# A change to a kernel

A Trainium2 kernel in raw Bass. Each change is traced through the code before it is run; then its result is given, and at the end why.

## The inputs

The reference program's inputs, by name, type and shape:

~~~text
x: float32 [32, 256, 256]
adj: float32 [256, 256]
L0_gnn_weight: float32 [256, 256]
L0_gnn_bias: float32 [256]
L0_ffn_weight: float32 [256, 256]
L1_gnn_Wq: float32 [256, 256]
L1_gnn_Wk: float32 [256, 256]
L1_gnn_Wv: float32 [256, 256]
L1_ffn_W: float32 [7, 160, 160]
L1_ffn_b: float32 [7, 160]
~~~

## The kernel

This version passes the check below. Parts that the changes do not touch are left out, as marked.

~~~python
from contextlib import ExitStack
import concourse.bass as bass
from concourse import mybir
from concourse.alu_op_type import AluOpType as ALU
ACT = mybir.ActivationFunctionType
AX = mybir.AxisListType
F32 = mybir.dt.float32
BF16 = mybir.dt.bfloat16
I32 = mybir.dt.int32
F32R = mybir.dt.float32r
PARTS = ("high", "low")
PRODUCTS = ((0, 0), (0, 1), (1, 0))
P = 128
EPS = 1e-5
FP8_MAX = 448.0
AMAX_FLOOR = 1e-12
MAGIC_SHIFT = float(1 << 20)
MIN_NORMAL = 2.0 ** -6
LEAST_MAGIC = 1.5 * MIN_NORMAL * MAGIC_SHIFT
MOST_MAGIC = 2.0 ** 126
EXPONENT_BITS = 0x7F800000
HALF_BIT = 0x00400000
SIGN_BIT = -(1 << 31)
INT_MAGIC = float(1 << 23)
MARK_COL, MUL_COL, OPCODE_COL = 0, 1, 29
NIBBLES_COL, NIBBLES = 64, 4
OUTPUT_COL, OUTPUT_W = 128, 32
NIB = 16
GE_A, GE_B, GE_OP, GE_RESULT = 0, 1, 30, 2
N_POS_USED = 2
def mlp_columns(layers, ge):
    rem, hid = ge - P, layers - 2
    chunks = P // rem
    widths = {"sq": hid * (2 * P + rem), "rm": hid * chunks * P, "in": N_POS_USED * (P + rem),
              "out_m": rem, "out_r": P, "b_main": layers, "b_rem": layers, "b_out": 1}
    at, start = {}, 0
    for name, width in widths.items():
        at[name] = slice(start, start + width)
        start += width
    return at, start
def adj_ffn_kernel(nc, x, adj, adj_turned, gnn_w, gnn_b, ffn_w, wq, wk, wv_turned, mlp, layers, ge, out):
    B, N, D = x.shape
    LAYERS, GE = layers, ge
    NT = N // P
    DT = D // P
    TILES = B * NT
    UB = 2
    UT = UB * NT
    UNITS = B // UB
    UW = UT * D
    BW = NT * D
    REM = GE - P
    CHUNKS = P // REM
    CW = 512
    SLOTS = CW * CHUNKS // N_POS_USED // P
    GROUP = 16
    GROUPS = TILES // GROUP
    SENT = 2
    HALF = SLOTS // 2
    BLOCKS = TILES // SLOTS
    HID = LAYERS - 2
    RELUS = LAYERS - 1
    NF = NIBBLES + 1
    x_rows = x.rearrange("b (h p) d -> p (b h) d", p=P)
    out_rows = out.rearrange("b (h p) d -> p (b h) d", p=P)
    with ExitStack() as ctx:
        def sb(name, shape, dt=F32):
            return ctx.enter_context(nc.sbuf_tensor(name, shape, dt))
        def sem(name):
            return ctx.enter_context(nc.semaphore(name))
        AHEAD = 3
        PIECES = 4
        x_all = sb("x_all", [P, TILES, D])
        xn_all = sb("xn_all", [P, TILES, D])
# ... lines 75 to 97 left out
        before = sb("before", [P, P])
# ... lines 99 to 117 left out
        shift = sb("shift", [P, 4, UT])
        std = sb("std", [P, 4, UT])
        rstd = sb("rstd", [P, 4, UT])
# ... lines 121 to 132 left out
        psum = ctx.enter_context(nc.psum_tensor("psum", [P, 8, 512], F32))
        bias_bc = q_rows[:, 0:2, :].rearrange("p t d -> p (t d)").bitcast(F32)
        def tiles(buf):
            return buf[:].rearrange("p (t d) -> p t d", d=D)
# ... lines 137 to 161 left out
        def take(n):
            taken[0] += n
            return room[:, taken[0] - n:taken[0]]
# ... lines 165 to 185 left out
        def unit(buf, k):
            return buf[:, bass.ds(UT * k, UT), :] if not isinstance(k, int) else buf[:, UT * k:UT * (k + 1), :]
        def block_of(rows, j):
            return rows[:, :, bass.ds(SLOTS * j, SLOTS)] if not isinstance(j, int) else rows[:, :, SLOTS * j:SLOTS * (j + 1)]
        def half(buf, k, b):
            t = UT * k + NT * b
            return buf[:, bass.ds(t, NT), :] if not isinstance(k, int) else buf[:, t:t + NT, :]
        def half_of(buf, b):
            return buf[:, b * BW:(b + 1) * BW]
        def column(buf, k):
            return buf[:, bass.ds(k, 1)] if not isinstance(k, int) else buf[:, k:k + 1]
        def after(k, first=0):
            return k >= first if isinstance(k, int) else True
# ... lines 199 to 204 left out
        ln_shift = [sem(f"ln{i}_shift") for i in range(4)]
# ... lines 206 to 209 left out
        ln_rows = [sem(f"ln{i}_rows") for i in range(4)]
# ... lines 211 to 227 left out
        hits_ready, codes_ready, base_ready = sem("hits_ready"), sem("codes_ready"), sem("base_ready")
# ... lines 229 to 248 left out
        def rows_of(w):
            return w.rearrange("(t p) d -> p t d", p=P)
        waited = {}
        def stand_alone(engine, name):
            if name not in waited:
                waited[name] = sem(f"waited_{name}")
            engine.sem_inc(waited[name], 1)
        Y, G = (1, 2), (3, 4)
        QT, QK, FFN, VB, REL, XT, ATT, SS = 0, (1, 2), (3, 4), (5, 6), (1, 2), (3, 4), (5, 6), 7
        PREP = 7
        MAIN, RB, LAST, FT = (1, 2, 3, 4), 5, 0, (6, 7)
        COUNTS, ARRIVE, TURN, BACK = 0, 5, (1, 2, 3, 4), (5, 6)
        block = ctx.enter_context(nc.Block())
        @block.sync
        def _(sp):
            for par in range(2):
                sp.dma_start(unit(x_all, par), unit(x_rows, par)).then_inc(x_loaded[par], 16)
            sp.dma_start(wv_raw.rearrange("p (e d) -> p e d", e=DT), rows_of(wv_turned)).then_inc(wv_loaded, 16)
            sp.dma_start(ffn_w_sb[:], rows_of(ffn_w)).then_inc(ffn_loaded, 16)
# ... lines 268 to 270 left out
            with sp.Fori(1, UNITS // 2) as j:
                for par in range(2):
                    sp.wait_ge(x_loaded[par], 16 * j)
                    stand_alone(sp, "sp")
                    sp.dma_start(unit(x_all, 2 * j + par), unit(x_rows, 2 * j + par)).then_inc(x_loaded[par], 16)
            def store(k):
                sp.wait_ge(base_ready, k + 1)
                stand_alone(sp, "sp")
                if after(k, 1):
                    sp.wait_ge(base_left, 16 * k)
                    sp.wait_ge(base_right, 16 * k)
                stand_alone(sp, "sp")
                sp.dma_start(unit(out_rows, k)[:, :, 0:OUTPUT_COL],
                             unit(x_all, k)[:, :, 0:OUTPUT_COL]).then_inc(base_left, 16)
                sp.dma_start(unit(out_rows, k)[:, :, OUTPUT_COL + OUTPUT_W:D],
                             unit(x_all, k)[:, :, OUTPUT_COL + OUTPUT_W:D]).then_inc(base_right, 16)
            store(0)
            with sp.Fori(1, UNITS) as k:
                store(k)
            for h in range(PIECES):
                some = slice(h * TILES // PIECES, (h + 1) * TILES // PIECES)
                sp.wait_ge(final_ready, h + 1)
                sp.dma_start(out_rows[:, some, OUTPUT_COL:OUTPUT_COL + OUTPUT_W],
                             x_all[:, some, OUTPUT_COL:OUTPUT_COL + OUTPUT_W]).then_inc(output_stored, 16)
            sp.wait_ge(base_left, 16 * UNITS)
            sp.wait_ge(base_right, 16 * UNITS)
            sp.wait_ge(output_stored, 16 * PIECES)
        @block.gpsimd
        def _(pool):
# ... lines 300 to 319 left out
            def add_bias(k):
                pool.wait_ge(ln_rows[0], k + 1)
                pool.tensor_tensor(unit(x_all, k), unit(x_all, k),
                                   bias_bc.unsqueeze(1).to_broadcast([P, UT, D]), ALU.add).then_inc(bias_added, 1)
            add_bias(0)
            pool.wait_ge(amax_parts, 1)
# ... lines 326 to 330 left out
            def scale_up(k):
                if after(k, 4):
                    pool.wait_ge(ss_done, k - 3)
                else:
                    pool.wait_ge(exponent_ready, k)
                for b in range(UB):
                    ins = pool.tensor_tensor(tiles(buf_w)[:, NT * b:NT * (b + 1)], half(xn_all, k, b),
                                             fscale_up[:].unsqueeze(1).to_broadcast([P, NT, D]), ALU.mult)
                ins.then_inc(scaled_ready, 1)
            def at_least_normal(k):
                pool.wait_ge(exponent_ready, k + 1)
                stand_alone(pool, "pool")
                for b in range(UB):
                    ins = pool.tensor_scalar(half_of(buf_m, b), half_of(buf_m, b), MOST_MAGIC, LEAST_MAGIC, ALU.min, ALU.max)
                ins.then_inc(magic_ready, 1)
            def rounded(k):
                pool.wait_ge(summed_ready, k + 1)
                if after(k, 1):
                    pool.wait_ge(q_turned, k)
                for b in range(UB):
                    ins = pool.tensor_tensor(q_rows[:, NT * b:NT * (b + 1), :].rearrange("p t d -> p (t d)"),
                                             half_of(buf_t, b), half_of(buf_m, b), ALU.subtract)
                ins.then_inc(q_ready, 1)
            def add_rows(k):
                pool.wait_ge(ln_rows[3], k + 1)
                for b in range(UB):
                    ins = pool.tensor_tensor(half(x_all, k, b), half(x_all, k, b), half(xn_all, k, b), ALU.add)
                ins.then_inc(base_ready, 1)
            def pair_squares(k):
                for b in range(UB):
                    pool.wait_ge(sq_ready, UB * k + b + 1)
                    pool.tensor_tensor(rel_sq[:, b, 0], rel_sq[:, b, 0], rel_sq[:, b, 1], ALU.add).then_inc(sq_paired, 1)
            def low_relations(k):
                for b in range(UB):
                    pool.wait_ge(rel_high, UB * k + b + 1)
                    if after(k, 1):
                        pool.wait_ge(att_done, UB * k)
                    for m in range(NT):
                        ins = pool.tensor_tensor(rel_t[1][:, b, m], rel_32[:, b, m], rel_t[0][:, b, m].bitcast(F32),
                                                 ALU.subtract)
                    ins.then_inc(rel_low, 1)
            at_least_normal(AHEAD - 1)
            rounded(AHEAD - 1)
            def phase_b(k, final=None):
                more = final is None or final + AHEAD < UNITS
                if more:
                    scale_up(k + AHEAD)
                if after(k, 2):
                    add_rows(k - 2)
                if more:
                    at_least_normal(k + AHEAD)
                low_relations(k)
                pair_squares(k)
                if more:
                    rounded(k + AHEAD)
            phase_b(0)
            phase_b(1)
            with pool.Fori(2, UNITS - AHEAD) as k:
                phase_b(k)
            for k in range(UNITS - AHEAD, UNITS):
                phase_b(k, final=k)
            add_rows(UNITS - 2)
            add_rows(UNITS - 1)
            pool.wait_ge(counted, 1)
            pool.partition_all_reduce(most[:], pos[:, TILES - 1:TILES], P, bass.bass_isa.ReduceOp.max).then_inc(most_ready, 1)
            pool.wait_ge(feats_step, 3)
            pool.memset(results, 0.0)
            pool.memset(result, 0.0)
            pool.memset(f_rows, 0.0).then_inc(zeroed, 1)
        @block.scalar
        def _(act):
            act.dma_start(adj_t[:], rows_of(adj_turned)).then_inc(adj_loaded, 16)
            act.dma_start(gnn_w_sb[:], rows_of(gnn_w)).then_inc(gnn_loaded, 16)
            act.dma_start(bias_bc, gnn_b.partition_broadcast(P)).then_inc(gnn_loaded, 16)
            def root(n, k, src=None):
                act.wait_ge(ln_moments[n], k + 1)
                act.activation(std[:, n], mv[:, :, 1], ACT.Sqrt, bias=eps[:, 0:1]).then_inc(ln_std[n], 1)
            def spread(n, k):
                act.wait_ge(ln_moments[n], k + 1)
                stand_alone(act, "act")
                for i in range(UT):
                    ins = act.activation(xn_all[:, UT * k + i, :], x_all[:, UT * k + i, :], ACT.Square,
                                         bias=nmean[:, i:i + 1], accum_out=squares[:, i:i + 1])
                ins.then_inc(ln_squares[n], 1)
                act.wait_ge(ln_squares[n], k + 1)
                act.activation(std[:, n], squares[:], ACT.Sqrt, scale=1.0 / D, bias=eps[:, 0:1]).then_inc(ln_std[n], 1)
            def scale_rows(n, k):
                act.wait_ge(ln_shift[n], k + 1)
                stand_alone(act, "act")
                for i in range(UT):
                    ins = act.activation(xn_all[:, UT * k + i, :], x_all[:, UT * k + i, :], ACT.Identity,
                                         scale=rstd[:, n, i:i + 1], bias=shift[:, n, i:i + 1])
                ins.then_inc(ln_rows[n], 1)
            act.wait_ge(consts_ready, 1)
            root(0, 0)
            def move_y(k, par, b):
                act.wait_ge(y_done, UB * k + b + 1)
                act.copy(y_t[par][:, b].rearrange("p e n -> p (e n)"), psum[:, Y[b], :]).then_inc(y_moved, 1)
            def phase_a(k, par, final=None):
                nxt2 = final is None or final + 2 < UNITS
                nxt3 = final is None or final + 3 < UNITS
                if final == UNITS - 1:
                    root(1, k)
                    return
                if nxt2:
                    move_y(k + 2, par, 0)
                spread(1, k)
                if nxt3:
                    root(0, k + 3)
                if nxt2:
                    move_y(k + 2, par, 1)
                scale_rows(1, k)
            root(0, 1)
            for b in range(UB):
                move_y(0, 0, b)
            root(0, 2)
            for b in range(UB):
                move_y(1, 1, b)
            act.wait_ge(wv_loaded, 16)
            act.copy(wv_t[0][:].rearrange("p e d -> p (e d)"), wv_raw).then_inc(weights_high, 1)
            phase_a(0, 0)
            with act.Fori(0, UNITS // 2 - 2) as j:
                phase_a(2 * j + 1, 1)
                phase_a(2 * j + 2, 0)
            for k in range(UNITS - 3, UNITS):
                phase_a(k, k % 2, final=k)
            act.wait_ge(prep_done, 1)
            act.copy(qk_w[0][:].rearrange("p e d -> p (e d)"), psum[:, PREP, :]).then_inc(weights_high, 1)
            def scale_up(k):
                if k:
                    act.wait_ge(exponent_ready, k)
                act.activation(buf_w[:], unit(xn_all, k).rearrange("p t d -> p (t d)"), ACT.Copy,
                               scale=fscale_up[:, 0:1]).then_inc(scaled_ready, 1)
            def rows_b(k):
                act.wait_ge(ln_shift[2], k)
                stand_alone(act, "act")
                for i in range(UT):
                    ins = act.activation(xn_b[:, i, :], x_all[:, UT * k + i, :], ACT.Identity,
                                         scale=rstd[:, 2, i:i + 1], bias=shift[:, 2, i:i + 1])
                ins.then_inc(ln_rows[2], 1)
            def move_q(k):
                act.wait_ge(q_turned, k + 1)
                act.copy(q_t[:].rearrange("p b e n -> p (b e n)"), psum[:, QT, :].bitcast(BF16)).then_inc(q_t_ready, 1)
            def move_xt(k):
                for b in range(UB):
                    act.wait_ge(xt_turned, UB * k + b + 1)
                    act.copy(xn_t[0][:, :, b, :], psum[:, XT[b], :].rearrange("p (e n) -> p e n", e=DT)).then_inc(xt_moved, 1)
            def move_qk(k, e):
                act.wait_ge(qk_done, DT * k + e + 1)
                act.copy(qk_t[0][:, e].rearrange("p b n -> p (b n)"), psum[:, QK[e], :]).then_inc(qk_moved, 1)
            def move_v(k, b):
                act.wait_ge(v_done, UB * k + b + 1)
                act.copy(v_sb[0][:, b].rearrange("p m d -> p (m d)"), psum[:, VB[b], :]).then_inc(v_moved, 1)
            def high_relations(k):
                for b in range(UB):
                    act.wait_ge(rel_masked, UB * k + b + 1)
                    act.copy(rel_t[0][:, b], rel_32[:, b]).then_inc(rel_high, 1)
            def square_relations(k, scaled_later):
                if scaled_later:
                    act.wait_ge(exponent_ready, k + AHEAD + 1)
                for b in range(UB):
                    act.activation(rel_sq[:, b], rel_32[:, b], ACT.Square).then_inc(sq_ready, 1)
            def root_norm(k):
                act.wait_ge(ss_done, k + 1)
                act.activation(std[:, 0], psum[:, SS, 0:UT], ACT.Sqrt).then_inc(norm_ready, 1)
            act.wait_ge(scales_ready, 1)
            scale_up(0)
            scale_up(1)
            move_q(0)
            scale_up(2)
            root(2, 0)
            move_xt(0)
            move_q(1)
            def phase_b(k, final=None):
                nxt = final is None or final + 1 < UNITS
                nxt2 = final is None or final + 2 < UNITS
                if nxt and after(k, 1):
                    rows_b(k + 1)
                move_qk(k, 0)
                move_qk(k, 1)
                if not after(k, 1):
                    root(2, k + 1)
                    rows_b(k + 1)
                if nxt2:
                    move_q(k + 2)
                if after(k, 1):
                    spread(3, k - 1)
                move_v(k, 0)
                high_relations(k)
                move_v(k, 1)
                if nxt:
                    move_xt(k + 1)
                square_relations(k, final is None or final + AHEAD < UNITS)
                if after(k, 1):
                    scale_rows(3, k - 1)
                if nxt2:
                    root(2, k + 2)
                root_norm(k)
            phase_b(0)
            with act.Fori(1, UNITS - AHEAD) as k:
                phase_b(k)
            for k in range(UNITS - AHEAD, UNITS):
                phase_b(k, final=k)
            root(3, UNITS - 1)
            act.wait_ge(mlp_loaded, 16)
            def relu(dst, src, bias, s):
                act.activation(dst, src, ACT.Relu, bias=bias).then_inc(s, 1)
            def high_layer(l):
                act.copy(mm_parts[l % 2][0], w_mm[:, l, :])
                act.copy(rm_parts[l % 2][0], w_rm[:, l]).then_inc(layer_high, 1)
            def mlp_block(j):
                if after(j, 1):
                    for l in (0, 1):
                        high_layer(l)
                for h in range(2):
                    act.wait_ge(f_turned, 2 * j + h + 1)
                    act.copy(f_t[:, h, :], psum[:, FT[h], :]).then_inc(f_t_ready, 1)
                for l in range(RELUS):
                    act.wait_ge(rem_done, RELUS * j + l + 1)
                    relu(hid_r[l % 2], psum[:, RB, :], b_rem[:, l:l + 1], hid_r_ready)
                    if l < HID:
                        act.wait_ge(hid_r_ready, RELUS * j + l + 1)
                        act.copy(hid_r_parts[l % 2][0], hid_r[l % 2]).then_inc(hid_r_high, 1)
                    for c in range(CHUNKS):
                        if c % 2 == 0:
                            act.wait_ge(main_done[c], RELUS * j + l + 1)
                            relu(hid[c], psum[:, MAIN[c], :], b_main[:, l:l + 1], hid_ready[c])
                        if l < HID:
                            act.wait_ge(hid_ready[c], RELUS * j + l + 1)
                            act.copy(hid_parts[c][0], hid[c]).then_inc(hid_high[c], 1)
                    if 1 <= l < HID - 1:
                        high_layer(l + 1)
                act.wait_ge(last_done, j + 1)
                act.activation(last_sb, psum[:, LAST, :], ACT.Identity, bias=b_out[:, 0:1]).then_inc(last_ready, 1)
            def move_part(g, which):
                act.wait_ge(part_turned, g + 1)
                if after(g, 2):
                    act.wait_ge(sent_back, g)
                act.copy(to_part_t[which].rearrange("p s q -> p (s q)"),
                         psum[:, TURN[0]:TURN[-1] + 1, :].rearrange("p b c -> p (b c)")).then_inc(part_moved, 1)
# ... lines 571 to 573 left out
            for h in range(2):
                some = range(h * GROUP // 2, (h + 1) * GROUP // 2)
                for i in some:
                    ins = act.activation(to_part[:, i, :], iota_p[:], ACT.Abs, scale=-1.0, bias=place[:, 0, i:i + 1])
                ins.then_inc(part_distance, 1)
                act.wait_ge(part_distance, h + 1)
                part = to_part[:, some[0]:some[-1] + 1]
                act.activation(part, part, ACT.Relu, scale=-1.0, bias=ones[:, 0:1]).then_inc(part_onehots, 1)
            move_part(0, 0)
            mlp_block(0)
# ... lines 584 to 596 left out
        def _(pe):
            pe.wait_ge(adj_loaded, 16)
            pe.wait_ge(gnn_loaded, 32)
            def y_part(k, par):
                pe.wait_ge(ln_rows[0], k + 1)
                for b in range(UB):
                    if after(k, 1):
                        pe.wait_ge(y_moved, UB * (k - 1) + b + 1)
                    for e in range(DT):
                        for m in range(NT):
                            mm = pe.matmul(psum[:, Y[b], e * N:(e + 1) * N],
                                           xn_a[par][:, b * NT + m, e * P:(e + 1) * P], adj_t[:, m, :],
                                           start=m == 0, stop=m == NT - 1)
                    mm.then_inc(y_done, 1)
            def gnn_part(k, par):
                for b in range(UB):
                    pe.wait_ge(y_moved, UB * k + b + 1)
                    if after(k, 1):
                        pe.wait_ge(x1_added, UB * (k - 1) + b + 1)
                    for h in range(NT):
                        for e in range(DT):
                            mm = pe.matmul(psum[:, G[b], h * D:(h + 1) * D],
                                           y_t[par][:, b, e, h * P:(h + 1) * P], gnn_w_sb[:, e, :],
                                           start=e == 0, stop=e == DT - 1)
                    mm.then_inc(gnn_done, 1)
# ... lines 622 to 635 left out
            def turn_q(k):
                pe.wait_ge(q_ready, k + 1)
                if after(k, 1):
                    pe.wait_ge(q_t_ready, k)
                bank = psum[:, QT, :].bitcast(BF16)
                for b in range(UB):
                    for e in range(DT):
                        for m in range(NT):
                            at = ((b * DT + e) * NT + m) * P
                            mm = pe.transpose(bank[:, at:at + P], q_rows[:, b * NT + m, e * P:(e + 1) * P], ident_bf[:])
                mm.then_inc(q_turned, 1)
            def ffn(k):
                pe.wait_ge(q_t_ready, k + 1)
                for b in range(UB):
                    if after(k, 2):
                        pe.wait_ge(xt_low, UB * (k - 2) + b + 1)
                    elif k == 1:
                        pe.wait_ge(xt_low, b + 1)
                    for h in range(NT):
                        for e in range(DT):
                            mm = pe.matmul(psum[:, FFN[b], h * D:(h + 1) * D], q_t[:, b, e, h * P:(h + 1) * P],
                                           ffn_wq[:, e, :], start=e == 0, stop=e == DT - 1)
                    mm.then_inc(ffn_done, 1)
            def turn_x(k, ffn_ahead=1):
                pe.wait_ge(ln_rows[2], k + 1)
                pe.wait_ge(x2_added, UB * (k + ffn_ahead + 1))
                for b in range(UB):
                    for e in range(DT):
                        for m in range(NT):
                            at = (e * NT + m) * P
                            mm = pe.transpose(psum[:, XT[b], at:at + P], xn_b[:, b * NT + m, e * P:(e + 1) * P], ident[:])
                    mm.then_inc(xt_turned, 1)
            def qk(k):
                if not after(k, 1):
                    pe.wait_ge(weights_low, 2)
                pe.wait_ge(xt_low, UB * (k + 1))
                for o in range(DT):
                    if after(k, 1):
                        pe.wait_ge(rel_masked, UB * (k - 1) + o + 1)
                    steps = [(e, w, x) for w, x in PRODUCTS for e in range(DT)]
                    for i, (e, w, x) in enumerate(steps):
                        mm = pe.matmul(psum[:, QK[o], :], qk_w[w][:, e, o * P:(o + 1) * P],
                                       xn_t[x][:, e].rearrange("p b n -> p (b n)"), start=i == 0, stop=i == len(steps) - 1)
                    mm.then_inc(qk_done, 1)
            def values(k, b):
                if after(k, 1):
                    pe.wait_ge(x3_added, UB * (k - 1) + b + 1)
                for m in range(NT):
                    steps = [(e, x, w) for x, w in PRODUCTS for e in range(DT)]
                    for i, (e, x, w) in enumerate(steps):
                        mm = pe.matmul(psum[:, VB[b], m * D:(m + 1) * D], xn_t[x][:, e, b, m * P:(m + 1) * P],
                                       wv_t[w][:, e, :], start=i == 0, stop=i == len(steps) - 1)
                mm.then_inc(v_done, 1)
            def relations(k):
                pe.wait_ge(qk_moved, DT * (k + 1))
                pe.wait_ge(qk_low, DT * (k + 1))
                for b in range(UB):
                    for m in range(NT):
                        steps = [(e, x, q) for x, q in PRODUCTS for e in range(DT)]
                        for i, (e, x, q) in enumerate(steps):
                            mm = pe.matmul(psum[:, REL[b], m * N:(m + 1) * N], xn_t[x][:, e, b, m * P:(m + 1) * P],
                                           qk_t[q][:, e, b, :], start=i == 0, stop=i == len(steps) - 1)
                    mm.then_inc(rel_done, 1)
            def attend(k):
                for b in range(UB):
                    pe.wait_ge(rel_high, UB * k + b + 1)
                    pe.wait_ge(v_low, UB * k + b + 1)
                    for h in range(NT):
                        steps = [(m, r, v) for r, v in PRODUCTS for m in range(NT)]
                        for i, (m, r, v) in enumerate(steps):
                            if h == 0 and r == 1 and m == 0:
                                pe.wait_ge(rel_low, UB * k + b + 1)
                            mm = pe.matmul(psum[:, ATT[b], h * D:(h + 1) * D], rel_t[r][:, b, m, h * P:(h + 1) * P],
                                           v_sb[v][:, b, m, :], start=i == 0, stop=i == len(steps) - 1)
                    mm.then_inc(att_done, 1)
            def sum_squares(k):
                if after(k, 1):
                    pe.wait_ge(norm_ready, k)
                for b in range(UB):
                    pe.wait_ge(sq_paired, UB * k + b + 1)
                    for h in range(NT):
                        mm = pe.matmul(psum[:, SS, b * NT + h:b * NT + h + 1], rel_sq[:, b, 0, h * P:(h + 1) * P],
                                       ones[:, 0:1], start=True, stop=True)
                mm.then_inc(ss_done, 1)
# ... lines 720 to 728 left out
            def phase_b(k, final=None):
                nxt = final is None or final + 1 < UNITS
                nxt2 = final is None or final + 2 < UNITS
                qk(k)
                if nxt2:
                    turn_q(k + 2)
                values(k, 0)
                if nxt2:
                    ffn(k + 2)
                relations(k)
                values(k, 1)
                if nxt:
                    turn_x(k + 1, ffn_ahead=1 if nxt2 else 0)
                attend(k)
                sum_squares(k)
# ... lines 744 to 768 left out
                    def from_high(c):
                        pe.wait_ge(hid_ready[c], done)
                        pe.wait_ge(hid_high[c], split)
                        for w in (0, 1):
                            pe.matmul(psum[:, MAIN[c], :], mm_parts[(l - 1) % 2][w], hid_parts[c][0],
                                      start=w == 0, stop=False)
                    def from_low(c):
                        pe.wait_ge(hid_low[c], split)
                        pe.matmul(psum[:, MAIN[c], :], mm_parts[(l - 1) % 2][0], hid_parts[c][1], start=False, stop=False)
# ... lines 778 to 814 left out
            def send(g):
                pe.wait_ge(part_onehots, g + 2)
                if after(g, 1):
                    pe.wait_ge(parcels_in, g)
                for i in range(GROUP):
                    if i % (GROUP // 2) == 0:
                        pe.wait_ge(parcels_ready, 2 * g + i // (GROUP // 2) + 1)
                    mm = pe.matmul(psum[:, ARRIVE, 0:SENT * TILES], to_part[:, i, :],
                                   parcels[:, i].rearrange("p f t -> p (f t)"), start=i == 0, stop=i == GROUP - 1)
                mm.then_inc(parcels_sent, 1)
            def turn_part(g):
                if after(g, 1):
                    pe.wait_ge(back_onehots, 3 * g)
                    pe.wait_ge(part_moved, g)
                per = CW // P
                for i in range(GROUP):
                    if not after(g, 1) and i % (GROUP // 2) == 0:
                        pe.wait_ge(part_onehots, 1 + i // (GROUP // 2))
                    mm = pe.transpose(psum[:, TURN[i // per], i % per * P:(i % per + 1) * P], to_part[:, i, :], ident[:])
                mm.then_inc(part_turned, 1)
            def send_back(g, which):
                pe.wait_ge(part_moved, g + 1)
                if after(g, 1):
                    pe.wait_ge(back_step, 5 * g)
                per = CW // TILES
                for i in range(GROUP):
                    mm = pe.matmul(psum[:, BACK[i // per], i % per * TILES:(i % per + 1) * TILES],
                                   to_part_t[which][:, i, :], results, start=True, stop=True)
                mm.then_inc(sent_back, 1)
# ... lines 844 to 867 left out
        def _(dve):
            def statistics(n, k):
                stand_alone(dve, "dve")
                for i in range(UT):
                    ins = dve.bn_stats(stats[:, i], tile_of(x_all, k, i))
                ins.then_inc(ln_stats[n], 1)
            def aggregate(n, k):
                dve.wait_ge(ln_stats[n], k + 1)
                stand_alone(dve, "dve")
                for i in range(UT):
                    ins = dve.bn_aggr(mv[:, i], stats[:, i])
                ins.then_inc(ln_moments[n], 1)
            def moments(n, k, nth=None):
                statistics(n, k)
                aggregate(n, k if nth is None else nth)
            def tile_of(buf, k, i):
                return buf[:, UT * k + i, :]
            def normalise(n, k, dst):
                dve.wait_ge(ln_std[n], k + 1)
                dve.reciprocal(rstd[:, n], std[:, n]).then_inc(ln_rstd[n], 1)
                dve.wait_ge(ln_rstd[n], k + 1)
                for i in range(UT):
                    ins = dve.tensor_scalar(dst(i), tile_of(x_all, k, i), mv[:, i, 0:1], rstd[:, n, i:i + 1],
                                            ALU.subtract, ALU.mult)
                ins.then_inc(ln_rows[n], 1)
            def mean(n, k):
                dve.tensor_scalar(nmean[:], sums[:], -1.0 / D, None, ALU.mult).then_inc(ln_moments[n], 1)
            def scale_and_shift(n, k):
                dve.wait_ge(ln_std[n], k + 1)
                if after(k, 1):
                    dve.wait_ge(ln_rows[n], k)
                dve.reciprocal(rstd[:, n], std[:, n]).then_inc(ln_rstd[n], 1)
                dve.wait_ge(ln_rstd[n], k + 1)
                if n == 2:
                    dve.scalar_tensor_tensor(out=shift[:, n], in0=mv[:, :, 0], scalar=-1.0, in1=rstd[:, n],
                                             op0=ALU.mult, op1=ALU.mult).then_inc(ln_shift[n], 1)
                else:
                    dve.tensor_tensor(shift[:, n], nmean[:], rstd[:, n], ALU.mult).then_inc(ln_shift[n], 1)
            def low(dst, src, high, s=None):
                ins = dve.tensor_tensor(dst, src, high.bitcast(F32), ALU.subtract)
                if s is not None:
                    ins.then_inc(s, 1)
            def exponents(m, w):
                return dve.tensor_scalar(m.bitcast(I32), w.bitcast(I32), EXPONENT_BITS, HALF_BIT,
                                         ALU.bitwise_and, ALU.bitwise_or)
            def at_least(m):
                return dve.tensor_scalar(m, m, LEAST_MAGIC, None, ALU.max)
            w_flat = ffn_w_sb[:].rearrange("p e d -> p (e d)")
            wa, wb = buf_n[:, 0:DT * D], buf_n[:, DT * D:2 * DT * D]
            def weight_scale():
                dve.wait_ge(amax_ready, 1)
                dve.wait_ge(consts_ready, 3)
                dve.tensor_scalar(amax[:, 1:2], amax[:, 1:2], AMAX_FLOOR, None, ALU.max).then_inc(wq_step, 1)
                dve.wait_ge(wq_step, 1)
                dve.reciprocal(finv[:, 1:2], amax[:, 1:2]).then_inc(wq_step, 1)
                dve.wait_ge(wq_step, 2)
                dve.tensor_scalar(fscale[:, 1:2], finv[:, 1:2], FP8_MAX, None, ALU.mult).then_inc(wq_step, 1)
            def weight_exponents():
                dve.wait_ge(wq_step, 3)
                dve.tensor_scalar(wa, w_flat, fscale[:, 1:2], MAGIC_SHIFT, ALU.mult, ALU.mult).then_inc(wq_step, 1)
                dve.wait_ge(wq_step, 4)
                exponents(wb, wa).then_inc(wq_step, 1)
            def weight_rounded():
                dve.wait_ge(wq_step, 5)
                at_least(wb).then_inc(wq_step, 1)
                dve.wait_ge(wq_step, 6)
                dve.scalar_tensor_tensor(out=wa, in0=w_flat, scalar=fscale[:, 1:2], in1=wb,
                                         op0=ALU.mult, op1=ALU.add).then_inc(wq_step, 1)
                dve.wait_ge(wq_step, 7)
                dve.tensor_tensor(ffn_wq[:].rearrange("p e d -> p (e d)"), wa, wb, ALU.subtract).then_inc(ffn_wq_ready, 1)
            def first_norm(k, par, j):
                dve.wait_ge(x_loaded[par], 16 * (j + 1))
                moments(0, k)
            def first_rows(k, par):
                if after(k, 2):
                    dve.wait_ge(y_done, UB * (k - 1))
                normalise(0, k, lambda i: xn_a[par][:, i, :])
            def add_gnn(k):
                dve.wait_ge(bias_added, k + 1)
                for b in range(UB):
                    dve.wait_ge(gnn_done, UB * k + b + 1)
                    for h in range(NT):
                        i = b * NT + h
                        ins = dve.scalar_tensor_tensor(
                            out=tile_of(x_all, k, i), in0=psum[:, G[b], h * D:(h + 1) * D], scalar=1.0,
                            in1=tile_of(x_all, k, i), op0=ALU.mult, op1=ALU.add, accum_out=sums[:, i:i + 1])
                    ins.then_inc(x1_added, 1)
                dve.wait_ge(x1_added, UB * (k + 1))
            def see_amax(k):
                dve.wait_ge(ln_rows[1], k + 1)
                dve.tensor_reduce(column(amax_u, k), unit(xn_all, k).rearrange("p t d -> p (t d)"), AX.X, ALU.max,
                                  apply_absolute_value=True).then_inc(amax_seen, 1)
            def phase_a(k, par, j3, final=None):
                nxt3 = final is None or final + 3 < UNITS
                add_gnn(k)
                if final == UNITS - 1:
                    moments(1, k, nth=0)
                    see_amax(k - 1)
                    normalise(1, k, lambda i: xn_all[:, UT * k + i, :])
                    return
                mean(1, k)
# ... lines 969 to 1006 left out
            def take_exponents(k):
                dve.wait_ge(scaled_ready, k + 1)
                if after(k, 1):
                    dve.wait_ge(q_ready, k)
                exponents(buf_m[:], buf_w[:]).then_inc(exponent_ready, 1)
            def add_magic(k):
                dve.wait_ge(magic_ready, k + 1)
                dve.scalar_tensor_tensor(out=buf_t[:], in0=unit(xn_all, k).rearrange("p t d -> p (t d)"),
                                         scalar=fscale[:, 0:1], in1=buf_m[:],
                                         op0=ALU.mult, op1=ALU.add).then_inc(summed_ready, 1)
            weight_exponents()
            def first_magic(k):
                take_exponents(k)
                dve.wait_ge(exponent_ready, k + 1)
                at_least(buf_m[:]).then_inc(magic_ready, 1)
            def first_rounded(k):
                add_magic(k)
                dve.wait_ge(summed_ready, k + 1)
                if k:
                    dve.wait_ge(q_turned, k)
                dve.tensor_tensor(q_rows[:].rearrange("p t d -> p (t d)"), buf_t[:], buf_m[:], ALU.subtract).then_inc(q_ready, 1)
# ... lines 1028 to 1031 left out
            def add_ffn(k):
                for b in range(UB):
                    dve.wait_ge(ffn_done, UB * k + b + 1)
                    dve.scalar_tensor_tensor(out=half(x_all, k, b), in0=psum[:, FFN[b], :].rearrange("p (h d) -> p h d", h=NT),
                                             scalar=fout[:, 0:1], in1=half(x_all, k, b),
                                             op0=ALU.mult, op1=ALU.add).then_inc(x2_added, 1)
                dve.wait_ge(x2_added, UB * (k + 1))
            def mask_relations(k, b):
                if after(k, 1):
                    dve.wait_ge(sq_ready, UB * k)
                    dve.wait_ge(rel_low, UB * k)
                dve.wait_ge(rel_done, UB * k + b + 1)
                dve.tensor_tensor(rel_32[:, b], psum[:, REL[b], :].rearrange("p (m n) -> p m n", m=NT), adj_nat[:],
                                  ALU.mult).then_inc(rel_masked, 1)
            def add_att(k):
                dve.wait_ge(norm_ready, k + 1)
                dve.reciprocal(rstd[:, 0], std[:, 0]).then_inc(inv_ready, 1)
                dve.wait_ge(inv_ready, k + 1)
                for b in range(UB):
                    for h in range(NT):
                        i = b * NT + h
                        ins = dve.scalar_tensor_tensor(
                            out=tile_of(x_all, k, i), in0=psum[:, ATT[b], h * D:(h + 1) * D],
                            scalar=rstd[:, 0, i:i + 1], in1=tile_of(x_all, k, i), op0=ALU.mult, op1=ALU.add,
                            accum_out=sums[:, i:i + 1])
                    ins.then_inc(x3_added, 1)
                dve.wait_ge(x3_added, UB * (k + 1))
            def hits(k):
                dve.wait_ge(ln_rows[3], k + 1)
                if after(k, 1):
                    dve.wait_ge(codes_ready, k)
                dve.scalar_tensor_tensor(
                    out=hit, in0=unit(xn_all, k)[:, :, NIBBLES_COL:NIBBLES_COL + NIBBLES * NIB], scalar=0.5,
                    in1=iota_down[:].unsqueeze(1).to_broadcast([P, UT, NIBBLES * NIB]),
                    op0=ALU.is_gt, op1=ALU.mult).then_inc(hits_ready, 1)
            def first_hits(k):
                dve.wait_ge(hits_ready, k + 1)
                dve.tensor_reduce(unit(code, k), hit.rearrange("p t (g i) -> p t g i", g=NIBBLES),
                                  AX.X, ALU.max).then_inc(codes_ready, 1)
            def nibbles(k):
                hits(k)
                first_hits(k)
            def finish(k):
                add_att(k)
                mean(3, k)
            def low_xt(k):
                for b in range(UB):
                    dve.wait_ge(xt_moved, UB * k + b + 1)
                    low(xn_t[1][:, :, b, :], psum[:, XT[b], :].rearrange("p (e n) -> p e n", e=DT), xn_t[0][:, :, b, :], xt_low)
            def low_qk(k, e):
                dve.wait_ge(qk_moved, DT * k + e + 1)
                low(qk_t[1][:, e].rearrange("p b n -> p (b n)"), psum[:, QK[e], :],
                    qk_t[0][:, e].rearrange("p b n -> p (b n)"), qk_low)
            def low_v(k, b):
                dve.wait_ge(v_moved, UB * k + b + 1)
                low(v_sb[1][:, b].rearrange("p m d -> p (m d)"), psum[:, VB[b], :],
                    v_sb[0][:, b].rearrange("p m d -> p (m d)"), v_low)
# ... lines 1089 to 1101 left out
            def phase_b(k, final=None):
                nxt = final is None or final + 1 < UNITS
                nxt2 = final is None or final + 2 < UNITS
                more = final is None or final + AHEAD < UNITS
                if after(k, 1):
                    finish(k - 1)
                low_qk(k, 0)
                low_qk(k, 1)
                if more:
                    take_exponents(k + AHEAD)
                if nxt2:
                    add_ffn(k + 2)
                mask_relations(k, 0)
                if after(k, 1):
                    scale_and_shift(3, k - 1)
                low_v(k, 0)
                mask_relations(k, 1)
                if more:
                    add_magic(k + AHEAD)
                low_v(k, 1)
                if nxt:
                    low_xt(k + 1)
                if nxt2:
                    statistics(2, k + 2)
                if after(k, 2):
                    hits(k - 2)
                if nxt2:
                    aggregate(2, k + 2)
                if after(k, 2):
                    first_hits(k - 2)
                if nxt2:
                    scale_and_shift(2, k + 2)
# ... lines 1134 to 1144 left out
            def xn_col(c):
                return xn_all[:, :, c]
# ... lines 1147 to 1150 left out
            dve.wait_ge(mask_step, 2)
            dve.tensor_tensor_scan(pos, ones[:], mask[:, 1], 0.0, ALU.mult, ALU.add).then_inc(counted, 1)
            dve.wait_ge(counted, 1)
            dve.tensor_tensor(slot_of, pos, mask[:, 1], ALU.mult).then_inc(slots_step, 1)
            dve.wait_ge(codes_ready, UNITS)
            by_tile = feats[:, 0:NIBBLES, :].rearrange("p f t -> p t f")
            dve.tensor_scalar(by_tile, code, -1.0, float(NIB), ALU.mult, ALU.add).then_inc(feats_step, 1)
            dve.wait_ge(feats_step, 1)
            dve.scalar_tensor_tensor(out=by_tile, in0=code, scalar=0.0, in1=by_tile,
# ... lines 1160 to 1164 left out
            dve.wait_ge(feats_step, 4)
            dve.tensor_reduce(sent_of[:, 0, :], by_tile, AX.X, ALU.add).then_inc(feats_step, 1)
            dve.wait_ge(sums_done, 1)
            dve.tensor_copy(total_i[:], psum[0:1, COUNTS, 1:2]).then_inc(total_int, 1)
            dve.tensor_copy(packed[:, 0:1], psum[:, COUNTS, 0:1]).then_inc(place_step, 1)
            dve.tensor_scalar(used, iota_slot, pos[:, TILES - 1:TILES], None, ALU.is_le).then_inc(place_step, 1)
            dve.wait_ge(place_step, 1)
            dve.tensor_scalar(place_i[:, 0], iota_slot, packed[:, 0:1], -1.0, ALU.add, ALU.add).then_inc(place_step, 1)
            dve.wait_ge(place_step, 3)
            dve.tensor_scalar(place_i[:, 1], place_i[:, 0], P.bit_length() - 1, None,
# ... lines 1175 to 1177 left out
            dve.wait_ge(place_step, 5)
            dve.tensor_scalar(place, place_i, 1.0, None, ALU.add).then_inc(place_step, 1)
            dve.wait_ge(place_step, 6)
            dve.tensor_tensor(place[:, 0], place[:, 0], used, ALU.mult).then_inc(place_step, 1)
# ... lines 1182 to 1184 left out
            def group(row, g):
                return row[:, bass.ds(GROUP * g, GROUP)] if not isinstance(g, int) else row[:, GROUP * g:GROUP * (g + 1)]
            def equal(out, slot_values, values):
                return dve.tensor_tensor(out, slot_values.unsqueeze(2).to_broadcast(out.shape),
                                         values.unsqueeze(1).to_broadcast(out.shape), ALU.is_equal)
            def send(g, which):
# ... lines 1191 to 1199 left out
                dve.wait_ge(pick_step, 3 * g + 2)
                dve.tensor_reduce(sent, parcels, AX.X, ALU.add).then_inc(pick_step, 1)
                equal(to_tile[which], group(place[:, 1], g), iota_slot).then_inc(onehots, 1)
                if after(g, 1):
# ... lines 1204 to 1212 left out
            def take_in(g):
                dve.wait_ge(parcels_sent, g + 1)
                came = psum[:, ARRIVE, 0:SENT * TILES].rearrange("p (f t) -> p f t", f=SENT)
                if after(g, 1):
                    dve.wait_ge(parcels_in, g)
                    dve.tensor_tensor(arrived, came, arrived, ALU.add).then_inc(parcels_in, 1)
                else:
                    dve.tensor_copy(arrived, came).then_inc(parcels_in, 1)
            def low_layer(l, nth):
                dve.wait_ge(layer_high, nth)
                low(mm_parts[l % 2][1], w_mm[:, l, :], mm_parts[l % 2][0])
                low(rm_parts[l % 2][1], w_rm[:, l], rm_parts[l % 2][0], layer_low)
# ... lines 1225 to 1250 left out
            def mlp_block(j):
# ... lines 1252 to 1257 left out
                for l in range(RELUS):
# ... lines 1259 to 1261 left out
                    def low_hid(c):
                        dve.wait_ge(hid_ready[c], RELUS * j + l + 1)
                        dve.wait_ge(hid_high[c], HID * j + l + 1)
                        low(hid_parts[c][1], hid[c], hid_parts[c][0], hid_low[c])
                    for c in range(1, CHUNKS, 2):
                        dve.wait_ge(main_done[c], RELUS * j + l + 1)
                        dve.tensor_scalar(hid[c], psum[:, MAIN[c], :], b_main[:, l:l + 1], 0.0,
                                          ALU.add, ALU.max).then_inc(hid_ready[c], 1)
                        if c == 1 and l < HID:
                            low_hid(0)
# ... lines 1272 to 1282 left out
                dve.wait_ge(clip_step, 4 * j + 1)
                dve.tensor_scalar(found[:], found[:], INT_MAGIC, INT_MAGIC, ALU.add, ALU.subtract).then_inc(clip_step, 1)
                dve.wait_ge(clip_step, 4 * j + 2)
                dve.scalar_tensor_tensor(out=packed[:], in0=found[:, 1], scalar=float(NIB), in1=found[:, 0],
                                         op0=ALU.mult, op1=ALU.add).then_inc(clip_step, 1)
                dve.wait_ge(clip_step, 4 * j + 3)
                into = results[:, bass.ds(SLOTS * j, SLOTS)] if not isinstance(j, int) else results[:, 0:SLOTS]
                dve.tensor_scalar(into, packed[:], 1.0, None, ALU.add).then_inc(clip_step, 1)
            mlp_block(0)
            dve.wait_ge(total_int, 1)
# ... lines 1293 to 1298 left out
            def take_back(g, which):
# ... lines 1300 to 1311 left out
                dve.wait_ge(back_step, 5 * g + 1)
                dve.tensor_reduce(got_back.unsqueeze(2), prod_s, AX.X, ALU.add).then_inc(back_step, 1)
                dve.wait_ge(back_step, 5 * g + 2)
                prod_t = prod.rearrange("p (t s) -> p t s", s=GROUP)
                dve.tensor_tensor(prod_t, sel[which].rearrange("p s t -> p t s"),
                                  got_back.unsqueeze(1).to_broadcast([P, TILES, GROUP]), ALU.mult).then_inc(back_step, 1)
                dve.wait_ge(back_step, 5 * g + 3)
                dve.tensor_reduce(back_sum.unsqueeze(2), prod_t, AX.X, ALU.add).then_inc(back_step, 1)
                dve.wait_ge(back_step, 5 * g + 4)
                dve.tensor_tensor(result, result, back_sum, ALU.add).then_inc(back_step, 1)
            take_back(0, 0)
            with dve.If(GROUP < longest):
# ... lines 1324 to 1327 left out
            dve.wait_ge(all_back, 1)
            dve.tensor_scalar(digit_i[:, 2], result, -1.0, None, ALU.add).then_inc(digit_step, 1)
            dve.wait_ge(digit_step, 1)
            dve.tensor_scalar(digit_i[:, 0], digit_i[:, 2], SIGN_BIT | (NIB - 1), None, ALU.bitwise_and).then_inc(digit_step, 1)
# ... lines 1332 to 1334 left out
            dve.tensor_scalar(digit, digit_i[:, 0:N_POS_USED].rearrange("p a t -> p t a"), 1.0, None,
                              ALU.add).then_inc(digit_step, 1)
            dve.wait_ge(digit_step, 4)
            dve.wait_ge(base_ready, UNITS)
            for h in range(PIECES):
                some = slice(h * TILES // PIECES, (h + 1) * TILES // PIECES)
# ... lines 1341 to 1347 left out
                dve.scalar_tensor_tensor(out=cols, in0=marks, scalar=2.0, in1=cols,
                                         op0=ALU.mult, op1=ALU.add).then_inc(final_ready, 1)
def lay_out_mlp(w, b):
    import numpy as np
# ... lines 1352 to 1379 left out
def kernel(x, adj, L0_gnn_weight, L0_gnn_bias, L0_ffn_weight, L1_gnn_Wq, L1_gnn_Wk, L1_gnn_Wv, L1_ffn_W, L1_ffn_b):
# ... lines 1381 to 1392 left out
    args = [nc.dram_tensor(name, a.shape, mybir.dt.from_np(a.dtype), kind="ExternalInput").ap()
            for name, a in laid.items()]
    out = nc.dram_tensor("out", x.shape, F32, kind="ExternalOutput").ap()
# ... lines 1396 to 1398 left out
~~~

## The check

Each version is built for the chip and then run in the instruction-level simulator with its race detector on. The run must end, and the outputs must be finite and agree with the reference within bounds. A version can fail by a data race, a semaphore race, a deadlock, NaN or inf, wrong values, a read of memory that it has not written, or a refusal by the build. The simulator fills memory that was never written with NaN and refuses most reads of bytes that still belong to an earlier tile.

## Change 1, to the kernel above

~~~diff
--- before.py
+++ after.py
@@ -375,8 +375,6 @@
                 more = final is None or final + AHEAD < UNITS
                 if more:
                     scale_up(k + AHEAD)
-                if after(k, 2):
-                    add_rows(k - 2)
                 if more:
                     at_least_normal(k + AHEAD)
                 low_relations(k)
@@ -389,7 +387,6 @@
                 phase_b(k)
             for k in range(UNITS - AHEAD, UNITS):
                 phase_b(k, final=k)
-            add_rows(UNITS - 2)
             add_rows(UNITS - 1)
             pool.wait_ge(counted, 1)
             pool.partition_all_reduce(most[:], pos[:, TILES - 1:TILES], P, bass.bass_isa.ReduceOp.max).then_inc(most_ready, 1)
@@ -421,6 +418,17 @@
                     ins = act.activation(xn_all[:, UT * k + i, :], x_all[:, UT * k + i, :], ACT.Identity,
                                          scale=rstd[:, n, i:i + 1], bias=shift[:, n, i:i + 1])
                 ins.then_inc(ln_rows[n], 1)
+            def base_rows(k):
+                act.wait_ge(ln_shift[3], k + 1)
+                stand_alone(act, "act")
+                for i in range(UT):
+                    ins = act.activation(xn_all[:, UT * k + i, 0:OUTPUT_COL], x_all[:, UT * k + i, 0:OUTPUT_COL], ACT.Identity,
+                                         scale=rstd[:, 3, i:i + 1], bias=shift[:, 3, i:i + 1])
+                ins.then_inc(ln_rows[3], 1)
+                for i in range(UT):
+                    ins = act.activation(x_all[:, UT * k + i, :], x_all[:, UT * k + i, :], ACT.Identity,
+                                         scale=rstd[:, 1, i:i + 1], bias=shift[:, 3, i:i + 1])
+                ins.then_inc(base_ready, 1)
             act.wait_ge(consts_ready, 1)
             root(0, 0)
             def move_y(k, par, b):
@@ -522,7 +530,7 @@
                     move_xt(k + 1)
                 square_relations(k, final is None or final + AHEAD < UNITS)
                 if after(k, 1):
-                    scale_rows(3, k - 1)
+                    base_rows(k - 1)
                 if nxt2:
                     root(2, k + 2)
                 root_norm(k)
@@ -902,6 +910,8 @@
                     dve.scalar_tensor_tensor(out=shift[:, n], in0=mv[:, :, 0], scalar=-1.0, in1=rstd[:, n],
                                              op0=ALU.mult, op1=ALU.mult).then_inc(ln_shift[n], 1)
                 else:
+                    if n == 3:
+                        dve.tensor_scalar(rstd[:, 1], rstd[:, n], 1.0, None, ALU.add)
                     dve.tensor_tensor(shift[:, n], nmean[:], rstd[:, n], ALU.mult).then_inc(ln_shift[n], 1)
             def low(dst, src, high, s=None):
                 ins = dve.tensor_tensor(dst, src, high.bitcast(F32), ALU.subtract)
~~~

### Trace

1. The hunks, in order.
 - Hunk 1: pool `phase_b` loses `add_rows(k - 2)`. This touches `x_all`, `xn_all`, `ln_rows[3]` and `base_ready`.
 - Hunk 2: the pool tail loses `add_rows(UNITS - 2)` and keeps `add_rows(UNITS - 1)`.
 - Hunk 3: new ACT `base_rows(k)`. It writes `xn_all` columns 0:128 and increments `ln_rows[3]`, then writes all columns of `x_all` in place using `rstd[:, 1]` and `shift[:, 3]`, and increments `base_ready`.
 - Hunk 4: ACT `phase_b` calls `base_rows(k - 1)` in place of `scale_rows(3, k - 1)`.
 - Hunk 5: DVE `scale_and_shift` with n == 3 also writes `rstd[:, 1] = rstd[:, 3] + 1.0`.

2. Arithmetic. The old result was x + (x·r + s), with `shift[:, n]` = `nmean`·r. The new one is x·(1 + r) + s, which is algebraically equal. The Trainium skill's ScalarE page says ACTIVATE computes func(scale·in + bias) in fp32, with the affine part as one fused multiply-add, so only the last rounding differs. The `shift` slot in the second loop is 3 and the scale slot is 1, as the formula needs. Values hold.

3. Who writes `rstd[:, 1]` before the first ACT read? DVE does `wait_ge(ln_rstd[n], k + 1)`, then the new `tensor_scalar`, then `tensor_tensor(...).then_inc(ln_shift[n], 1)`. The new write has no increment of its own. The increment sits on the next DVE instruction, and the VectorE queue is strict FIFO. `low_layer` has the same shape: a first `low` with no semaphore, then a second that increments `layer_low`. ACT waits `ln_shift[3] >= k + 1` before reading. The new DVE input `rstd[:, 3]` is covered by the `ln_rstd` wait. The following `tensor_tensor` does not read `rstd[:, 1]`, so no unwaited read-after-write arises on DVE.

4. Is `rstd[:, 1]` still live from phase A? Its readers there are ACT `scale_rows(1, k)` for k up to UNITS-2, and DVE `scale_and_shift(1, k)` and `normalise(1, UNITS - 1)`. The first new write is in DVE `phase_b(1)`, behind `wait_ge(ln_std[3], 1)`. That increment comes from ACT `spread(3, 0)`, queued after all of phase A. DVE's own reads are earlier on DVE and are covered by its wait on `ln_rows[1]` in `see_amax(UNITS - 1)`. The slot is free.

5. `ln_rows[3]` is now incremented before the second loop. Can DVE overwrite `shift[:, 3]` or `rstd[:, 1]` while that loop still reads them? The wait `dve.wait_ge(ln_rows[n], k)` no longer covers the second loop. Trip by trip:
 - In ACT `phase_b(1)`, `base_rows(0)` runs both loops, followed by `root(2, 3)` and `root_norm(1)`.
 - In ACT `phase_b(2)`, `spread(3, 1)` increments `ln_std[3]` to 2.
 - In DVE `phase_b(2)`, `finish(1)` waits `norm_ready >= 2`, which comes from `root_norm(1)`. Then `scale_and_shift(3, 1)` waits `ln_std[3] >= 2`.
 Both increments belong to ACT instructions behind the second loop of `base_rows(0)`, and each reaches its value only once that instruction has completed. The skill calls ScalarE's queue strict FIFO. A middle k repeats this with `ln_std[3] >= k`. The last `scale_and_shift(3, UNITS - 2)` stands behind `spread(3, UNITS - 2)`, which is after `base_rows(UNITS - 3)`. The suspicion closes on the `ln_std` wait.

6. In-place writes of `x_all` unit k-1. The earlier DVE writer `add_att(k - 1)` ends in `wait_ge(x3_added, UB * k)`; then `mean` increments `ln_moments[3]`, on which ACT `spread(3, k - 1)` waits. On ACT, the Square pass and the first loop read tile i, and the second loop writes tile i four instructions after its first-loop read; this is a write after a read on one FIFO engine. Each second-loop instruction reads and writes one identical pattern, element by element, and no second-loop instruction reads what another wrote. Other DVE accesses in the same period, `add_ffn(k + 2)` and `statistics(2, k + 2)`, use another unit. SP reads the unit only after `base_ready`. No unordered pair appears.

7. `xn_all` is normalised only in columns 0:128 now. `spread(3)` leaves finite squares in the rest. The printed late reader `hits` takes `NIBBLES_COL:NIBBLES_COL + NIBBLES * NIB`, which is 64:128 and ends exactly at the bound. The named columns for `xn_col`, such as 0, 1 and 29, lie below 128. `store` reads `x_all`, not `xn_all`. The pool reader of all columns is gone for units 0 to UNITS-2. For unit UNITS-1, ACT calls only `root(3, UNITS - 1)`. The matching DVE normalisation is in left-out lines, but that path is not edited and its rows come from a different function than `base_rows`. The write of squares and the new partial write are ordered by `wait_ge(ln_squares[n], k + 1)`.

8. `base_ready` totals. ACT calls `base_rows(k - 1)` for k = 1..UNITS-1, giving UNITS-1 increments; pool adds one, for UNITS in all. `store(UNITS - 1)` and the DVE wait `base_ready >= UNITS` are met exactly.

9. Could pool's increment stand in for an ACT one, letting `store(UNITS - 2)` pass at UNITS-1 too early? Pool `add_rows(UNITS - 1)` waits `ln_rows[3] >= UNITS`. ACT supplies UNITS-1 of those, so one more is needed, from the last unit's normalisation. `normalise` waits `ln_std[n]`, whose last increment is from ACT `root(3, UNITS - 1)`, queued after `base_rows(UNITS - 2)` with its `base_ready` increment. Pool's increment therefore follows every ACT one. The left-out DVE tail is not needed beyond the count that `ln_rows[3] >= UNITS` already demands in the unedited code. Two incrementing engines leave no ambiguous wait here.

10. Waits lost with the removed pool calls. `add_rows` held pool until `ln_rows[3]`. The remaining pool work keeps its own waits: `scale_up` on `ss_done` (its first call on `exponent_ready`), `at_least_normal` on `exponent_ready`, `low_relations` on `rel_high` and `att_done`, `pair_squares` on `sq_ready`, and `rounded` on `summed_ready` and `q_turned`. The final memsets wait `feats_step >= 3`, which DVE raises only after `codes_ready >= UNITS`. Nothing printed leaned on the removed waits.

11. Cycles. `base_rows(k - 1)` waits on `ln_shift[3] >= k`, as `scale_rows` did, in the same place in ACT's stream. Its new work adds no wait. DVE's new instruction adds none either. The removed pool wait only loosens the schedule, so no new cycle forms.

12. Legality. `rstd[:, 1, i:i + 1]` and `shift[:, 3, i:i + 1]` are [P, 1] fp32 SBUF pointers, legal as ACT scale and bias. Input and output are SBUF fp32 tiles with no bank involved. The `tensor_scalar` form with `1.0, None, ALU.add` is a plain DVE op on SBUF. No buffer is added, so space does not change.

13. Weighing. The riskiest new access is the second loop's read of `rstd[:, 1]` and `shift[:, 3]` after `ln_rows[3]` has already risen. It closes on `dve.wait_ge(ln_std[n], k + 1)`, fed by `spread(3, ...)` behind that loop on ACT. The second risk is the mixed increments of `base_ready`, closed by `pool.wait_ge(ln_rows[3], k + 1)` at its last value. A small remainder rests on left-out readers of `xn_all` above column 127. The forecast is that the version passes.

Verdict before the run: it passes the check (chance of passing: 83 in 100).

### Result

The version failed with a data race.

~~~text
RaceCondition: Single-core race (core 0)
WRITE(x_all) without proper synchronization with prior op READ(x_all) which is Activation instruction #236, but this WRITE is only synchronized with Activation instructions through #228.
Prior Instruction I-773 : ACT Activation out=[dt.float32@xn_all_set:R[Activation_tmp_710][[16384, 128], [1, 128]]] in=[dt.float32@x_all_set:R[Activation_tmp_708][[16384, 128], [1, 128]], dt.float32@shift_set+12:[[16, 128], [1, 1]], dt.float32@rstd_set+12:[[16, 128], [1, 1]], 0] func=ActivationFunctionType.Identity 
Current Instruction I-777 : ACT Activation out=[dt.float32@x_all_set:R[Activation_tmp_708][[16384, 128], [1, 256]]] in=[dt.float32@x_all_set:R[Activation_tmp_708][[16384, 128], [1, 256]], dt.float32@shift_set+12:[[16, 128], [1, 1]], dt.float32@rstd_set+4:[[16, 128], [1, 1]], 0] func=ActivationFunctionType.Identity 
~~~

## Trying a fix

The message refuses I-777, a write of `x_all`, against I-773, a read of it: the read is Activation instruction #236, while the write is synchronized only through #228. I-773 is the first loop of `base_rows` at i = 0: 128 columns, with scale and bias both at offset 12, slot 3 times `UT` of 4. I-777 is the second loop's i = 0: 256 columns in place, scale at offset 4, slot 1. Step 6 named this pair but took queue order as enough. Only `ins.then_inc(ln_rows[3], 1)` lies between the loops, and ACT waits on nothing there. The added in-place loop set it off. A repair must make ACT wait for its first loop; that increment already marks its end, so the wait belongs directly after it. No other printed line of the change repeats the slip.

~~~diff
--- before.py
+++ after.py
@@ -426,4 +426,6 @@
                                          scale=rstd[:, 3, i:i + 1], bias=shift[:, 3, i:i + 1])
                 ins.then_inc(ln_rows[3], 1)
+                act.wait_ge(ln_rows[3], k + 1)
+                stand_alone(act, "act")
                 for i in range(UT):
                     ins = act.activation(x_all[:, UT * k + i, :], x_all[:, UT * k + i, :], ACT.Identity,
~~~

`base_rows(k)` makes increment k + 1 of `ln_rows[3]` on its fourth first-loop instruction, so the wait covers all four reads before any write of `x_all`. ACT itself supplies the count, so no cycle arises, and later increments come after the wait. `stand_alone` follows the form used before ACT's other dynamic-address loops. What remains is a fault hidden so far: the two engines that increment `base_ready`, or a left-out reader of `xn_all` beyond column 127. Passing is likely. Chance of passing: 85 in 100.

The patched version passed the check.

The run confirms that ordering the second loop of `base_rows` behind its first removes the race, and no second fault showed; the patched version was not run on a chip. The patch cures the fault. The first in-place write now waits for all four reads, not only for that of its own tile. Whether the added `stand_alone` is needed was not tested alone.

## Why change 1 failed

The deciding rule comes from the message: for this checker, a write on ACT after a read on ACT of the same bytes needs a wait that covers the read or an explicit drain, and queue order does not count. Before the change the in-place write was Pool's, in `add_rows`, behind `pool.wait_ge(ln_rows[3], k + 1)`. The change moved the write to ACT and brought no such wait with it.

On a chip, the ScalarE queue is strict FIFO by the Trainium skill's TensorE and PSUM pages. Its ScalarE page says back-to-back ACTIVATEs overlap by about 93 ns, and three other ACTIVATEs stand between the read and the write of one tile. Harm is therefore unlikely, but strict FIFO order alone is not shown here to keep a later ACT write from overtaking an earlier ACT read. Chip behaviour was not run.

The trace in hindsight. Step 6 is the false step. It reached the right pair and closed it with "this is a write after a read on one FIFO engine", taking issue order as completion order. The printed code gave a warning: `spread` puts `act.wait_ge(ln_squares[n], k + 1)` between its own loop and the dependent Sqrt, and `mlp_block` waits on `hid_r_ready` before the copy that follows `relu`, both within ACT. Those are reads after writes, but they show that at these places the kernel does not rely on ACT queue order for a dependence between two ACT instructions.

Step 2 is inexact where it says that only the last rounding differs: the new `tensor_scalar` also rounds 1 + r, and the separate final add is gone. This played no part in the failure.

Step 3 also leans on FIFO and the drain for the `rstd[:, 1]` write, which has no increment of its own. The patched version keeps that hunk, so the check accepts it, which settles nothing about a chip. Step 5 takes each ACT semaphore value to imply that the earlier loop has completed; that too rests on queue order, though the patched version was accepted. Step 13 ranked other accesses as the riskiest and left out the pair from step 6.

To carry over. When an added ACT instruction overwrites what an earlier ACT instruction reads, look for a wait on ACT between the two that covers the read, whether on ACT's own semaphore or on one that another engine raises after the read; an increment that ACT waits for neither directly nor through another engine does not order them for this checker.
